# A change to a kernel

A Trainium2 kernel in raw Bass. Each change is traced through the code before it is run; then its result is given, and at the end why.

## The inputs

From the reference program:

~~~python
kernel_name = 'mk_decoder_postln_d1_seqx_r8_4095b5'
~~~

The reference program's inputs, by name, type and shape:

~~~text
x: float32 [64, 128, 128]
ctx_1024: float32 [64, 120, 128]
L0_attn_Wq: float32 [128, 128]
L0_attn_bq: float32 [128]
L0_attn_Wk: float32 [128, 128]
L0_attn_bk: float32 [128]
L0_attn_Wv: float32 [128, 128]
L0_attn_bv: float32 [128]
L0_attn_Wo: float32 [128, 128]
L0_attn_bo: float32 [128]
L0_xattn_ln_m_g: float32 [128]
L0_xattn_ln_m_b: float32 [128]
L0_xattn_ln_l_g: float32 [128]
L0_xattn_ln_l_b: float32 [128]
L0_xattn_Wq: float32 [128, 1024]
L0_xattn_Wkv: float32 [128, 2048]
L0_xattn_Wout: float32 [1024, 128]
L0_ffn_gate_w: float32 [8, 128]
L0_ffn_w_gate: float32 [8, 128, 176]
L0_ffn_w_up: float32 [8, 128, 176]
L0_ffn_w_down: float32 [8, 176, 128]
L0_ffn_sw_gate: float32 [128, 352]
L0_ffn_sw_up: float32 [128, 352]
L0_ffn_sw_down: float32 [352, 128]
~~~

## The kernel

This version passes the check below. Parts that the changes do not touch are left out, as marked.

~~~python
from contextlib import ExitStack
import concourse.bass as bass
from concourse import mybir
F32 = mybir.dt.float32
F32R = mybir.dt.float32r
ALU = mybir.AluOpType
ACT = mybir.ActivationFunctionType
AX = mybir.AxisListType.X
P = 128
EXPERTS = 8
B = 64
S = 128
D = 128
C = 120
H = 16
# ... lines 16 to 24 left out
def pipelined(engine, step, count=B, head=4, tail=4):
# ... lines 26 to 31 left out
class Room:
    def __init__(self, nc, stack, tag):
        self.nc, self.stack, self.tag = nc, stack, tag
    def sbuf(self, name, shape, dtype=F32):
        return self.stack.enter_context(self.nc.sbuf_tensor(f"{self.tag}_{name}", shape, dtype))
    def psum(self, name, shape):
        return self.stack.enter_context(self.nc.psum_tensor(f"{self.tag}_{name}", shape, F32))
    def sem(self, name):
        return self.stack.enter_context(self.nc.semaphore(f"{self.tag}_{name}"))
def constants(nc, ident, tri):
    with ExitStack() as stack:
# ... lines 43 to 46 left out
        def _(pool):
            nc.gpsimd.memset(ident[:], 0.0).then_inc(filled, 1)
            nc.gpsimd.memset(tri[:], 1.0).then_inc(filled, 1)
            pool.wait_ge(filled, 2)
            nc.gpsimd.affine_select(out=ident[:], in_=ident[:], compare_op=ALU.not_equal, fill=1.0, base=0,
# ... lines 52 to 55 left out
class LaterWeights:
    def __init__(self, nc, stack, gains, w_q, w_kv, w_out, gate_w, w_gate, w_up, w_down, sw_gate, sw_up, sw_down):
        room = Room(nc, stack, "w")
        I = w_q.shape[1]
# ... lines 60 to 76 left out
    def load(self, sp):
        gains, w_q, w_kv, w_out, gate_w, w_gate, w_up, w_down, sw_gate, sw_up, sw_down = self.sources
        sp.dma_start(self.wq[:], w_q).then_inc(self.attention_loaded, 16)
        sp.dma_start(self.wkv[:], w_kv).then_inc(self.attention_loaded, 16)
        sp.dma_start(self.wo[:], w_out.rearrange("(j p) d -> p j d", p=P)).then_inc(self.attention_loaded, 16)
        for n, g in enumerate(gains):
            sp.dma_start(self.gain[:, n:n + 1], g.rearrange("(d o) -> d o", o=1)).then_inc(self.gains_loaded, 16)
        sp.dma_start(self.gw_rows[:], gate_w).then_inc(self.gains_loaded, 16)
        for n, (w, sw) in enumerate(((w_gate, sw_gate), (w_up, sw_up))):
            sp.dma_start(self.rows[:, n, 0:self.FE].rearrange("p (e f) -> p e f", f=self.F),
                         w.rearrange("e d f -> d e f")).then_inc(self.mlps_loaded, 16)
            sp.dma_start(self.rows[:, n, self.FE:self.FA], sw).then_inc(self.mlps_loaded, 16)
        half, full = self.F // 2, self.FS // P
        for n in range(2):
            sp.dma_start(self.down[:, :, n, :], w_down[:, n * half:(n + 1) * half, :].rearrange("e f d -> f e d")
                         ).then_inc(self.mlps_loaded, 16)
        sp.dma_start(self.shared_down[:, 0:full, :], sw_down[0:full * P].rearrange("(n p) d -> p n d", p=P)
                     ).then_inc(self.mlps_loaded, 16)
        sp.dma_start(self.shared_down[0:self.FS - full * P, full, :], sw_down[full * P:self.FS]
                     ).then_inc(self.mlps_loaded, 16)
# ... lines 97 to 99 left out
REGION = [per * S + P for per in PER]
BLOCKS = [(2 * per * S + EXPERTS * (P - 1)) // P for per in PER]
FIRST_BLOCK = [sum(BLOCKS[:n]) for n in range(BATCHES + 1)]
TOTAL = FIRST_BLOCK[BATCHES]
SPARE = [blocks - 2 * per * S // P for blocks, per in zip(BLOCKS, PER)]
BATCH_ROWS = [EXPERTS * region + spare * P for region, spare in zip(REGION, SPARE)]
FIRST_ROW = [sum(BATCH_ROWS[:n]) for n in range(BATCHES + 1)]
PER_CLOSE = EXPERTS + max(SPARE)
WIDTH = D + 4
GROUP = 4
TOKENS = GROUP * S
# ... lines 111 to 116 left out
STEPS = 26
RANK_STEP, SLOT_STEP = 17, 19
# ... lines 119 to 121 left out
class Slots:
    def __init__(self, nc, stack, later):
# ... lines 124 to 127 left out
        self.results = nc.dram_tensor("sorted_results", (2 * B * S + BATCHES * PER_CLOSE * P, D), F32, kind="Internal").ap()
        self.turned = nc.dram_tensor("turned_rows", (B // 2, D, 2 * S), F32, kind="Internal").ap()
        raw = later.rows[:].rearrange("p n f -> p (n f)")
        at = 8 * WIDTH
        self.staged = raw[:, 0:at].rearrange("p (b c u w) -> p b c u w", b=2, c=2, u=2)
        self.xT = raw[:, at:at + 4 * S].rearrange("p (b t) -> p b t", b=2)
        at += 4 * S
        longest = max(BLOCKS)
        self.passed = raw[0:1, at:at + longest * EXPERTS]
        at += longest * EXPERTS
        self.over = raw[0:1, at:at + max(PER) * EXPERTS]
        at += max(PER) * EXPERTS
        self.summed = raw[0:1, at:at + EXPERTS * EXPERTS].rearrange("o (e f) -> o e f", f=EXPERTS)
        at += EXPERTS * EXPERTS
        self.upto = raw[0:1, at:at + EXPERTS * EXPERTS].rearrange("o (e f) -> o e f", f=EXPERTS)
        at += EXPERTS * EXPERTS
        self.found = raw[0:1, at:at + 2 * longest].rearrange("o (n k) -> o n k", n=2)
        at += 2 * longest
        self.count, self.needed, self.until, self.skip = (
            raw[0:1, at + n * EXPERTS:at + (n + 1) * EXPERTS] for n in range(4))
# ... lines 148 to 165 left out
        self.before = room.sbuf("before", [P, P], F32R)
# ... lines 167 to 183 left out
        self.logit_psum, self.shifted_ready = room.sem("logit_psum"), room.sem("shifted_ready")
        self.score_ready = room.sem("score_ready")
        self.routed, self.rank_psum = room.sem("routed"), room.sem("rank_psum")
# ... lines 187 to 206 left out
    def scatter(self, pool, n, c, u):
        pool.wait_ge(self.twin_ready, n * 2 + 2)
        pool.wait_ge(self.routed, (n + 1) * STEPS)
        self.nc.gpsimd.indirect_dma_start(self.rows, bass.IndirectOffsetOnAxis(self.slot[:, n % 2, c, u:u + 1], 0),
                                          self.staged[:, n % 2, c, u, :], None).then_inc(self.scattered[n % 2], 16)
    def empty_rows(self, pool, rows, n, k):
        if k == 0:
            self.nc.gpsimd.memset(rows, 0.0).then_inc(self.empty_ready, 1)
        elif k == 1:
            self.nc.gpsimd.iota(self.empty_id[:], [[P, PER_CLOSE]], base=2 * B * S + n * PER_CLOSE * P, channel_multiplier=1
# ... lines 217 to 220 left out
    def turned_rows(self, act, bank, n):
        act.wait_ge(self.xT_psum, n + 1)
        wait(act, self.turned_stored[n % 2], n // 2 * 16)
        self.nc.scalar.copy(self.xT[:, n % 2, :], bank[:, 0:2 * S]).then_inc(self.xT_ready, 1)
    def scores_of(self, act, n):
        act.wait_ge(self.shifted_ready, n + 1)
        wait(act, self.routed, n * STEPS)
        self.nc.scalar.activation(self.score[:], self.shifted[:], ACT.Exp).then_inc(self.score_ready, 1)
    def turn_rows(self, pe, bank, ident, n):
        pe.wait_ge(self.staged_ready, n * 2 + 2)
        for u in range(2):
            last = self.nc.tensor.transpose(bank[:, u * S:(u + 1) * S], self.staged[:, n % 2, 0, u, 0:D], ident[:])
        last.then_inc(self.xT_psum, 1)
    def logits(self, pe, bank, n):
        pe.wait_ge(self.xT_ready, n + 1)
        for u in range(2):
            last = self.nc.tensor.matmul(bank[:, 2 * S + u * EXPERTS:2 * S + (u + 1) * EXPERTS],
                                         self.xT[:, n % 2, u * S:(u + 1) * S], self.gwT[:], start=True, stop=True)
        last.then_inc(self.logit_psum, 1)
    def ranks(self, pe, bank, n):
        pe.wait_ge(self.routed, n * STEPS + RANK_STEP - 1)
        at = 3 * S
        self.nc.tensor.matmul(bank[:, at:at + 3 * EXPERTS], self.ones[:], self.picked[:, 0:3].rearrange("p k e -> p (k e)"),
                              start=True, stop=False)
        self.nc.tensor.matmul(bank[:, at:at + 2 * EXPERTS].rearrange("p (u e) -> p u e", u=2), self.before[:],
                              self.picked[:, 1:4:2], start=False, stop=True).then_inc(self.rank_psum, 1)
    def route(self, dve, bank, n, first_k, end_k):
        v = self.nc.vector
        par = n % 2
        base = self.base[:, batch_of(n)]
        top, z, at, two, den, inv_den, second = (self.col[:, k, :] for k in range(7))
# ... lines 252 to 254 left out
        routed = self.routed
        def across(column):
            return column.unsqueeze(2).broadcast_to([P, 2, EXPERTS])
        logit = bank[:, 2 * S:2 * S + 2 * EXPERTS].rearrange("p (u e) -> p u e", u=2)
        rank = bank[:, 3 * S:3 * S + 2 * EXPERTS].rearrange("p (u e) -> p u e", u=2)
        grown = bank[:, 3 * S + 2 * EXPERTS:3 * S + 3 * EXPERTS]
        for k in range(first_k, end_k):
# ... lines 262 to 267 left out
            wait(dve, routed, n * STEPS + k)
            if k == 0:
                done = v.tensor_reduce(top, logit, AX, ALU.max)
            elif k == 1:
                done = v.tensor_tensor(shifted[:], logit, across(top), ALU.subtract)
                done.then_inc(self.shifted_ready, 1)
                dve.wait_ge(self.shifted_ready, n + 1)
                dve.sem_inc(routed, 1)
# ... lines 276 to 284 left out
            elif k in (6, 12):
                done = v.tensor_reduce(at, order[:], AX, ALU.min)
            elif k in (7, 13):
                done = v.tensor_tensor(chosen[:, k // 13], order[:], across(at), ALU.is_equal)
# ... lines 289 to 322 left out
            done.then_inc(routed, 1)
    def table(self, dve, n, k):
        v = self.nc.vector
        blocks, per, after = BLOCKS[n], PER[n], n * TABLE
# ... lines 327 to 374 left out
    def close_regions(self, sp, rows, n):
        at = FIRST_ROW[n] + EXPERTS * REGION[n]
        sp.dma_start(self.rows[at:at + SPARE[n] * P, :].rearrange("(k p) w -> p k w", p=P),
# ... lines 378 to 385 left out
    def load_all(self, sp, g):
        for n in range(2):
            sp.dma_start(self.all_xT[:, g % 2, n * 2 * S:(n + 1) * 2 * S], self.turned[g * 2 + n]
# ... lines 389 to 392 left out
def linear_attention(nc, X, lat, ident, tri, x, weights, biases, later):
# ... lines 394 to 396 left out
    PAIRS = B // 2
    CHUNKS = (0, 1, 4, 8, 16, 24)
    LOW = 32
    ROWS = 64
    with ExitStack() as stack:
# ... lines 402 to 411 left out
        turned = room.sbuf("turned", [P, 4, S])
# ... lines 413 to 459 left out
        def here(s):
            return there(s, PAIRS)
# ... lines 462 to 464 left out
        def _(sp):
            def load_chunk(n):
                first, end = CHUNKS[n] * 2, (CHUNKS + (PAIRS,))[n + 1] * 2
                sp.dma_start(X[:, first * D:end * D].rearrange("s (b d) -> s b d", d=D),
                             x[first:end].rearrange("b s d -> s b d")).then_inc(x_loaded[n], 16)
            for n, weight in enumerate(weights):
# ... lines 471 to 473 left out
            def step(t, par):
                s5 = t - 5
                if here(s5):
                    sp.wait_ge(nlat_ready, s5 * 2 + 2)
                    sp.dma_start(rows_of(lat, s5, slice(0, S)), nlat[:, 1 - par]).then_inc(lat_stored[1 - par], 16)
                if isinstance(t, int) and t == 5:
                    later.load(sp)
            pipelined(sp, step, PAIRS, 6, 6)
            for par in range(2):
                sp.wait_ge(lat_stored[par], 16 * PAIRS // 2)
        @block.gpsimd
        def _(pool):
# ... lines 486 to 520 left out
            pipelined(pool, step, PAIRS, 6, 4)
        @block.scalar
        def _(act):
# ... lines 524 to 533 left out
            nc.scalar.copy(w[:], ps_t[:]).then_inc(wT_ready, 1)
            def step(t, par):
                s3, s4 = t - 3, t - 4
                if here(t):
                    act.wait_ge(xT_psum, t + 1)
                    nc.scalar.copy(turned[:, 0:2, :], ps_t[:, 0:2 * S]).then_inc(xT_ready, 1)
# ... lines 540 to 557 left out
                if here(s3):
                    act.wait_ge(aT_psum, s3 + 1)
                    nc.scalar.copy(turned[:, 2:4, :], ps_t[:, 2 * S:4 * S]).then_inc(aT_ready, 1)
                if here(t):
# ... lines 562 to 575 left out
                    nc.scalar.copy(v[:, par].rearrange("p u d -> p (u d)"), ps_vy[:, 0:2 * D]).then_inc(v_ready, 1)
            pipelined(act, step, PAIRS, 4, 4)
        @block.vector
        def _(dve):
# ... lines 580 to 639 left out
            pipelined(dve, step, PAIRS, 6, 4)
        @block.tensor
        def _(pe):
            pe.wait_ge(w_loaded, 64)
            for n in range(4):
                last = nc.tensor.transpose(ps_t[:, n * D:(n + 1) * D], w_rows[:, n, :], ident[:])
# ... lines 646 to 651 left out
            def turn_rows(t):
# ... lines 653 to 655 left out
                for u in range(2):
                    last = nc.tensor.transpose(ps_t[:, u * S:(u + 1) * S], X[:, (t * 2 + u) * D:(t * 2 + u + 1) * D],
                                               ident[:])
                last.then_inc(xT_psum, 1)
            turn_rows(0)
            def step(t, par):
# ... lines 662 to 670 left out
                if here(s3):
                    pe.wait_ge(att_ready, s3 + 1)
                    wait(pe, aT_ready, s3)
                    for u in range(2):
                        last = nc.tensor.transpose(ps_t[:, (2 + u) * S:(3 + u) * S],
                                                   att[:, u].rearrange("p h e -> p (h e)"), ident[:])
# ... lines 677 to 713 left out
            pipelined(pe, step, PAIRS, 4, 4)
def split_product(nc, out, stationary, moving, first=True, last=True):
    nc.tensor.matmul(out, stationary[0], moving[1], start=first, stop=False)
    nc.tensor.matmul(out, stationary[1], moving[0], start=False, stop=False)
    return nc.tensor.matmul(out, stationary[0], moving[0], start=False, stop=last)
def cross_attention(nc, X, lat, ctx, ident, tri, later, slots):
    DH = 64
    I = H * DH
    K = C + S
    KT = K // 2
    PAIRS = H // 2
    UNITS = 2 * PAIRS
# ... lines 726 to 736 stand in the diff
        wq, wkv, wo, gain = later.wq, later.wkv, later.wo, later.gain
        M_part = [room.sbuf(f"M_{n}", [P, H, D], F32R) for n in ("hi", "lo")]
        wv_part = [room.sbuf(f"wv_{n}", [P, I], F32R) for n in ("hi", "lo")]
        nk = room.sbuf("nk", [KT, 2, 2, 2, D])
        kT_full = room.sbuf("kT_full", [P, 2, K])
        kT_part = [room.sbuf(f"kT_{n}", [P, 2, 2, K], F32R) for n in ("hi", "lo")]
        G_part = [room.sbuf(f"G_{n}", [P, 2, 2, 2, S], F32R) for n in ("hi", "lo")]
        V = room.sbuf("V", [KT, 2, 2, 2, I // 2])
        nmax = room.sbuf("nmax", [P, RINGS, 2])
        total = room.sbuf("total", [P, RINGS, 2])
        inv = room.sbuf("inv", [P, RINGS, 2])
        prob = room.sbuf("prob", [P, RINGS, 2, K])
        probT = room.sbuf("probT", [P, 2 * GANG, 2, 2, S])
        wqT = probT[:, 0:2].rearrange("p a h t q -> p (a h t) q")
        wkT = probT[:, 2:4].rearrange("p a h t q -> p (a h t) q")
        outT = room.sbuf("outT", [P, GANGS, 2, 2, S])
        stat = room.sbuf("stat", [P, 2, 6])
        hsum, mom, half, gwT, ids, index = slots.hsum, slots.mom, slots.half, slots.gwT, slots.ids, slots.index
        before, ones, picked = slots.before, slots.ones, slots.picked
# ... lines 756 to 759 left out
        ps_S = room.psum("ps_S", [P, BANKS, 512])
        ps_T = room.psum("ps_T", [P, 2, 512])
        ps_O = room.psum("ps_O", [P, 512])
# ... lines 763 to 765 left out
        staged_ready, routed, mom_ready = slots.staged_ready, slots.routed, slots.mom_ready
        part_ready = room.sem("part_ready")
        ctx_loaded = [room.sem(f"ctx_loaded{n}") for n in range(2)]
        lat_loaded = [room.sem(f"lat_loaded{n}") for n in range(2)]
# ... lines 770 to 774 left out
        kT_psum, kT_ready = room.sem("kT_psum"), room.sem("kT_ready")
        kT_hi_ready, kT_lo_ready = room.sem("kT_hi_ready"), room.sem("kT_lo_ready")
        G_psum, G_hi_ready, G_lo_ready = room.sem("G_psum"), room.sem("G_hi_ready"), room.sem("G_lo_ready")
        V_psum, V_ready = room.sem("V_psum"), room.sem("V_ready")
        S_psum, max_ready, exp_ready = room.sem("S_psum"), room.sem("max_ready"), room.sem("exp_ready")
        inv_ready, prob_ready = room.sem("inv_ready"), room.sem("prob_ready")
        T_psum, probT_ready, O_psum = room.sem("T_psum"), room.sem("probT_ready"), room.sem("O_psum")
        outT_ready, y_psum = room.sem("outT_ready"), room.sem("y_psum")
        sum_ready, stat_ready = room.sem("sum_ready"), room.sem("stat_ready")
        block = stack.enter_context(nc.Block())
        def rounds(engine, body):
            for r in range(ROUNDS):
                body(r, r % 2)
        def later_round(r):
            return not isinstance(r, int) or r > 0
        @block.sync
        def _(sp):
            def load(b, par):
                pair = bass.ds(b, 2)
                sp.dma_start(nk[0:C, par, :, 0, :], ctx[pair].rearrange("b s d -> s b d")).then_inc(ctx_loaded[par], 16)
                sp.dma_start(nk[C:KT, par, :, 0, :], lat[pair, 0:KT - C, :].rearrange("b s d -> s b d")
                             ).then_inc(lat_loaded[par], 16)
                sp.dma_start(nk[:, par, :, 1, :], lat[pair, KT - C:S, :].rearrange("b s d -> s b d")
                             ).then_inc(lat_loaded[par], 16)
            load(0, 0)
            load(2, 1)
            for r in range(2, ROUNDS):
                sp.wait_ge(kT_psum, r - 1)
                load(r * 2, r % 2)
                if r > 2:
                    slots.store_turned(sp, r - 3)
                if r == MADE + 2:
                    sp.wait_ge(slots.empty_ready, 3)
# ... lines 808 to 815 stand in the diff
            for n in range(2):
                sp.wait_ge(slots.scattered[n], FIRST[1] // 4 * 64)
            for q in range(LOADS):
                slots.load_rows(sp, q)
            for g in range(2):
                sp.wait_ge(slots.turned_stored[g], 32)
# ... lines 822 to 829 stand in the diff
            pool.wait_ge(set_ready, 1)
            def keys_hi(n, par):
                wait_apart(pool, set_ready, (kT_ready, n + 1))
                nc.gpsimd.tensor_copy(kT_part[0][:, par], kT_full[:]).then_inc(kT_hi_ready, 1)
            def keys_lo(n, par):
                pool.wait_ge(kT_hi_ready, n + 1)
                nc.gpsimd.tensor_tensor(kT_part[1][:, par], kT_full[:], kT_part[0][:, par].bitcast(F32), ALU.subtract
                                        ).then_inc(kT_lo_ready, 1)
            def context_deviation(n):
# ... lines 839 to 858 left out
                else:
                    e = slice((k - 2) * half_e, (k - 1) * half_e)
                    pool.wait_ge(part_ready, n * 5 + 2)
                    nc.gpsimd.tensor_tensor(later.gate_up[1][:, e, n, :], raw[:, e, :],
                                            later.gate_up[0][:, e, n, :].bitcast(F32), ALU.subtract).then_inc(part_ready, 1)
            def weights(n, k):
                pool.wait_ge(inv_ready, n + 1)
                nc.gpsimd.tensor_tensor(prob[:, k], prob[:, k], inv[:, k].unsqueeze(2).broadcast_to([P, 2, K]), ALU.mult
                                        ).then_inc(prob_ready, 1)
# ... lines 868 to 874 stand in the diff
                        slots.deviation(pool, r - 1)
                    if s in (5, 8) and r:
# ... lines 877 to 885 stand in the diff
                    if s == 10 and r:
# ... lines 887 to 895 stand in the diff
            nc.gpsimd.iota(ids[:], [[B * S, 2], [S, B]], base=0, channel_multiplier=1).then_inc(set_ready, 1)
            nc.gpsimd.iota(slots.number_i[:], [[1, max(BLOCKS)]], base=0, channel_multiplier=0).then_inc(set_ready, 1)
            nc.gpsimd.memset(ones[:].bitcast(F32), 1.0).then_inc(set_ready, 1)
            nc.gpsimd.memset(picked[:].bitcast(F32), 0.0).then_inc(set_ready, 1)
            for e in range(EXPERTS):
                nc.gpsimd.memset(index[:, e:e + 1], float(e)).then_inc(set_ready, 1)
                for n in range(BATCHES):
                    nc.gpsimd.memset(slots.base[:, n, e:e + 1], float(FIRST_ROW[n] + e * REGION[n])).then_inc(set_ready, 1)
            nc.gpsimd.tensor_tensor(before[:], tri[:], ident[:], ALU.subtract).then_inc(set_ready, 1)
# ... lines 905 to 911 left out
            for k in range(2):
                weights(k, k)
            rounds(pool, body)
            for u in range(2):
                slots.scatter(pool, ROUNDS - 3, 1, u)
            pool.wait_ge(part_ready, 10)
            pool.wait_ge(slots.X_ready, ROUNDS - 1)
        @block.scalar
        def _(act):
            act.wait_ge(later.attention_loaded, 48)
            nc.scalar.copy(wv_part[0][:], wkv[:, I:2 * I]).then_inc(wv_hi_ready, 1)
            for n in range(4):
                act.wait_ge(wT_psum, n + 1)
                dst = (wqT, wkT)[n // 2]
                nc.scalar.copy(dst[:, n % 2 * 4:n % 2 * 4 + 4, :], ps_S[:, n % 2, :]).then_inc(wT_ready, 1)
            for n in range(4):
                act.wait_ge(M_psum, n + 1)
                nc.scalar.mul(M_part[0][:, n // 2 * 8 + n % 2:n // 2 * 8 + n % 2 + 7:2, :], ps_T[:, n % 2, :],
                              DH ** -0.5).then_inc(M_hi_ready, 1)
            def G_hi(n, pair):
                act.wait_ge(G_psum, n + 1)
                nc.scalar.copy(G_part[0][:, pair], ps_G[:]).then_inc(G_hi_ready, 1)
            def exponentials(n, k):
                act.wait_ge(max_ready, n + 1)
                for h in range(2):
                    nc.scalar.activation(prob[:, k, h, :], ps_S[:, n % BANKS, h * K:(h + 1) * K], ACT.Exp,
# ... lines 938 to 961 stand in the diff
        def _(dve):
            dve.wait_ge(later.gains_loaded, 80)
            def keys(n):
                dve.wait_ge(kT_psum, n + 1)
                wait(dve, kT_lo_ready, n)
                rows = ps_V[:, 0:2 * K].rearrange("p (u k) -> p u k", u=2)
                nc.vector.tensor_scalar(kT_full[:, :, 0:C], rows[:, :, 0:C], gain[:, 0:1], gain[:, 1:2], ALU.mult, ALU.add)
                nc.vector.tensor_scalar(kT_full[:, :, C:K], rows[:, :, C:K], gain[:, 2:3], gain[:, 3:4], ALU.mult, ALU.add
                                        ).then_inc(kT_ready, 1)
            def context_moments(n, par):
                wait_apart(dve, later.gains_loaded, (ctx_loaded[par], landed(n, par)), (ctx_ready, n * 2))
# ... lines 973 to 977 left out
            def G_lo(n, pair):
                dve.wait_ge(G_hi_ready, n + 1)
                nc.vector.tensor_tensor(G_part[1][:, pair].rearrange("p h u q -> p (h u q)"), ps_G[:],
                                        G_part[0][:, pair].bitcast(F32).rearrange("p h u q -> p (h u q)"), ALU.subtract
                                        ).then_inc(G_lo_ready, 1)
            def V_copy(n, hf, u, tile):
                dve.wait_ge(V_psum, n + 1)
                nc.vector.tensor_copy(V[:, hf, u, tile, :], ps_V[0:KT, :]).then_inc(V_ready, 1)
            def out_copy(n, g):
                dve.wait_ge(O_psum, n + 1)
                nc.vector.tensor_copy(outT[:, g].rearrange("p j u q -> p (j u q)"), ps_O[:]).then_inc(outT_ready, 1)
            def maxima(n, k):
                dve.wait_ge(S_psum, n + 1)
                nc.vector.tensor_reduce(nmax[:, k, :], ps_S[:, n % BANKS, 0:2 * K].rearrange("p (h k) -> p h k", h=2), AX,
                                        ALU.max, negate=True).then_inc(max_ready, 1)
            def inverse(n, k):
                dve.wait_ge(exp_ready, n * 2 + 2)
                nc.vector.reciprocal(inv[:, k, :], total[:, k, :]).then_inc(inv_ready, 1)
            def residual(r):
                dve.wait_ge(y_psum, r + 1)
                wait(dve, staged_ready, r * 2)
                nc.vector.tensor_tensor(hsum[:].rearrange("p u d -> p (u d)"), ps_V[:, 0:2 * D],
                                        X[:, bass.ds(r * 2 * D, 2 * D)], ALU.add).then_inc(sum_ready, 1)
                dve.wait_ge(sum_ready, r + 1)
                for u in range(2):
                    nc.vector.bn_stats(stat[:, u, :], hsum[:, u, :]).then_inc(stat_ready, 1)
                for u in range(2):
                    wait_apart(dve, later.gains_loaded, (stat_ready, r * 2 + u + 1))
# ... lines 1006 to 1037 stand in the diff
                dve.wait_ge(M_hi_ready, n + 1)
                heads = slice(n // 2 * 8 + n % 2, n // 2 * 8 + n % 2 + 7, 2)
                nc.vector.scalar_tensor_tensor(M_part[1][:, heads, :], ps_T[:, n % 2, :].rearrange("p (h d) -> p h d", h=4),
                                               DH ** -0.5, M_part[0][:, heads, :].bitcast(F32), ALU.mult, ALU.subtract
                                               ).then_inc(M_lo_ready, 1)
            context_moments(0, 0)
            dve.wait_ge(wv_hi_ready, 1)
            nc.vector.tensor_tensor(wv_part[1][:], wkv[:, I:2 * I], wv_part[0][:].bitcast(F32), ALU.subtract
                                    ).then_inc(wv_lo_ready, 1)
            M_lo(0)
            M_lo(1)
            keys(0)
            M_lo(2)
            M_lo(3)
            context_moments(1, 1)
            for k in range(4):
                V_copy(k, 0, k // 2, k % 2)
                if k < 2:
                    G_lo(k, k)
            maxima(0, 0)
# ... lines 1058 to 1064 stand in the diff
            residual(ROUNDS - 1)
        @block.tensor
        def _(pe):
            def keys(n, par):
                pe.wait_ge(ctx_ready, n * 2 + 2)
                pe.wait_ge(lat_loaded[par], (n - par) * 16 + 32)
                for u in range(2):
                    for tile in range(2):
                        at = u * K + tile * KT
                        last = nc.tensor.transpose(ps_V[:, at:at + KT], nk[:, par, u, tile, :], ident[0:KT, 0:KT])
                last.then_inc(kT_psum, 1)
            pe.wait_ge(later.attention_loaded, 48)
            for n in range(4):
# ... lines 1078 to 1080 left out
                for j in range(4):
                    jj = n % 2 * 4 + j
                    last = nc.tensor.transpose(ps_S[:, n % 2, j * D:(j + 1) * D], src[:, jj * D:(jj + 1) * D], ident[:])
                last.then_inc(wT_psum, 1)
            pe.wait_ge(wT_ready, 4)
            for n in range(4):
                if n == 2:
                    keys(0, 0)
# ... lines 1089 to 1091 left out
                for j in range(4):
                    jj = n // 2 * 4 + j
                    last = nc.tensor.matmul(ps_T[:, n % 2, j * D:(j + 1) * D], wqT[odd:odd + DH, jj, :],
# ... lines 1095 to 1099 left out
            nc.tensor.transpose(ps_O[:, 0:EXPERTS], later.gw_rows[:], ident[0:EXPERTS, 0:EXPERTS]).then_inc(wT_psum, 1)
# ... lines 1101 to 1107 left out
            def make_V(keys_par, hf, u, tile):
                split_product(nc, ps_V[0:KT, :], [k[:, keys_par, u, tile * KT:(tile + 1) * KT] for k in kT_part],
                              [w[:, hf * 512:(hf + 1) * 512] for w in wv_part]).then_inc(V_psum, 1)
            def scores(k, u, keys_par, pair):
                for h in range(2):
                    last = split_product(nc, ps_S[:, k, h * K:(h + 1) * K], [g[:, pair, h, u, :] for g in G_part],
                                         [t[:, keys_par, u, :] for t in kT_part])
                last.then_inc(S_psum, 1)
            def output(r):
                pe.wait_ge(outT_ready, r * GANGS + GANGS)
                for u in range(2):
                    for j in range(PAIRS):
                        last = nc.tensor.matmul(ps_V[:, u * D:(u + 1) * D], outT[:, j // 2, j % 2, u, :], wo[:, j, :],
                                                start=(j == 0), stop=(j == PAIRS - 1))
                last.then_inc(y_psum, 1)
            def weighted_values(g):
                half = g % 2 * GANG
                for k in range(GANG):
                    j, u = g * 2 + k // 2, k % 2
                    for tile in range(2):
                        for h in range(2):
                            last = nc.tensor.matmul(ps_O[h * DH:(h + 1) * DH, k * S:(k + 1) * S],
                                                    V[:, j // 4, u, tile, (j % 4 * 2 + h) * DH:(j % 4 * 2 + h + 1) * DH],
                                                    probT[0:KT, half + k, h, tile, :], start=(tile == 0), stop=(tile == 1))
                last.then_inc(O_psum, 1)
            def gang_output(n):
                r, g = n // GANGS, n % GANGS
                pe.wait_ge(probT_ready, n * GANG + GANG)
                if g % 2 == 0:
                    pe.wait_ge(V_ready, r * 8 + 4 + g * 2)
                wait(pe, outT_ready, n)
# ... lines 1139 to 1195 stand in the diff
                    pe.wait_ge(V_ready, k)
                make_V(0, 0, k // 2, k % 2)
                if k < 2:
                    if k:
                        pe.wait_ge(G_lo_ready, k)
                    make_G(k, 0, k)
            pe.wait_ge(G_lo_ready, 2)
            scores(0, 0, 0, 0)
# ... lines 1204 to 1212 stand in the diff
    HALF = F // 2
    LAST = B // 2 - 1
    SENDS = 2
    BACKS = 5
    DEEP = 4
    NS = -(-FS // P)
    PIECES = 8
    SHARED_FROM = 8
    LATE = 2
    LATE_FROM = TOTAL + 1
# ... lines 1223 to 1228 left out
    ROUTE_LAST = {0: (LAST - 1, RANK_STEP, SLOT_STEP), 1: (LAST - 1, SLOT_STEP, STEPS), 2: (LAST, 0, 2), 4: (LAST, 2, 9),
                  5: (LAST, 9, RANK_STEP), 7: (LAST, RANK_STEP, 22), 8: (LAST, 22, STEPS)}
    rows_of = [min(P, FS - n * P) for n in range(NS)]
    with ExitStack() as stack:
# ... lines 1233 to 1280 left out
        def load_back(engine, g, c):
            wait(engine, sum_ready, g - BACKS + 1)
            at = c * B * S + g * TOKENS
            engine.dma_start(back[:, g % BACKS, c], slots.results[at:at + TOKENS, :].rearrange("(b s) d -> s b d", s=S)
# ... lines 1285 to 1386 left out
        def _(act):
            def hi(i):
                act.wait_ge(x_psum, i + 1)
                wait(act, gu_psum, i - 1)
                nc.scalar.copy(xT_part[0][:, i % 2, :], ps_x[:, 0:P]).then_inc(hi_ready, 1)
# ... lines 1392 to 1395 left out
            def turn(i):
                act.wait_ge(h_psum, i + 1)
                wait(act, y_psum, i - 1)
                nc.scalar.copy(hT[:, i % 2, :], ps_h[0:HALF, 0:2 * P]).then_inc(hT_ready, 1)
            def all_hi(g):
                act.wait_ge(all_loaded[g % 2], (g // 2 + 1) * 32)
                wait(act, up_psum, (g - 1) * NS)
                nc.scalar.copy(all_part[0][:, g % 2, :], all_xT[:, g % 2, :]).then_inc(all_hi_ready, 1)
# ... lines 1404 to 1444 left out
        def _(dve):
# ... lines 1446 to 1500 left out
            for t in range(STEPS_ALL):
# ... lines 1502 to 1516 left out
                if t in ROUTE_LAST:
                    slots.route(dve, ps_s, *ROUTE_LAST[t])
                if 0 <= t - TABLE_AT < TABLE:
                    slots.table(dve, 1, t - TABLE_AT)
# ... lines 1521 to 1530 left out
        def _(pe):
            def turn_rows(i):
                pe.wait_ge(rows_loaded[i // SET % LOADS], through(i // SET, LOADS))
                wait(pe, lo_ready, i)
                nc.tensor.transpose(ps_x[:, 0:P], x_rows[:, i % RING, 0:D], ident[:]).then_inc(x_psum, 1)
# ... lines 1536 to 1541 left out
            def turn_hidden(i):
                pe.wait_ge(hidden_ready, i + 1)
                wait(pe, hT_ready, i)
                for n in range(2):
                    at = n * P
                    last = nc.tensor.transpose(ps_h[0:HALF, at:at + P], hidden[:, i % 2, n * HALF:(n + 1) * HALF], ident[:])
# ... lines 1548 to 1556 left out
            def shared(g, k):
# ... lines 1558 to 1568 left out
                elif k < NS + GROUP:
                    q = k - NS
                    if q == 0:
                        if g == 0:
                            pe.wait_ge(slots.routed, LAST * STEPS + SLOT_STEP)
                        pe.wait_ge(all_hidden_ready, (g + 1) * NS)
                        wait(pe, added, g)
                    for n in range(NS):
                        rows = rows_of[n]
                        last = nc.tensor.matmul(ps_s[:, q * D:(q + 1) * D], all_hidden[0:rows, g % 2, n, q * S:(q + 1) * S],
# ... lines 1579 to 1583 left out
            for t in range(STEPS_ALL):
# ... lines 1585 to 1588 left out
                if t == 0:
                    slots.ranks(pe, ps_s, LAST - 1)
                if t == 1:
                    pe.wait_ge(slots.routed, (LAST - 1) * STEPS + SLOT_STEP)
                    slots.turn_rows(pe, ps_s, ident, LAST)
                if t == 2:
                    slots.logits(pe, ps_s, LAST)
                if t == 6:
                    slots.ranks(pe, ps_s, LAST)
# ... lines 1598 to 1608 left out
def decoder(nc, x, ctx, Wq, bq, Wk, bk, Wv, bv, Wo, bo, m_g, m_b, l_g, l_b, xWq, xWkv, xWout,
            gate_w, w_gate, w_up, w_down, sw_gate, sw_up, sw_down, out):
    lat = nc.dram_tensor("latents", (B, S, D), F32, kind="Internal").ap()
    with ExitStack() as stack:
        X = stack.enter_context(nc.sbuf_tensor("X", [P, B * D], F32))
        ident = stack.enter_context(nc.sbuf_tensor("ident", [P, P], F32))
# ... lines 1615 to 1617 left out
        constants(nc, ident, tri)
        linear_attention(nc, X, lat, ident, tri, x, (Wq, Wk, Wv, Wo), (bq, bk, bv, bo), later)
        slots = Slots(nc, stack, later)
        cross_attention(nc, X, lat, ctx, ident, tri, later, slots)
        experts(nc, X, ident, later, slots, out)
# ... lines 1623 to 1626 left out
def kernel(**inputs):
# ... lines 1628 to 1636 left out
    args.append(nc.dram_tensor("out_dram", (B, S, D), F32, kind="ExternalOutput").ap())
# ... lines 1638 to 1640 left out
~~~

## The check

Each version is built for the chip and then run in the instruction-level simulator with its race detector on. The run must end, and the outputs must be finite and agree with the reference within bounds. A version can fail by a data race, a semaphore race, a deadlock, NaN or inf, wrong values, a read of memory that it has not written, or a refusal by the build. The simulator fills memory that was never written with NaN and refuses most reads of bytes that still belong to an earlier tile.

## Change 1, to the kernel above

~~~diff
--- before.py
+++ after.py
@@ -726,11 +726,13 @@
     ROUNDS = B // 2
     RINGS = 4
     BANKS = 3
-    LEAD = 3
+    LEAD = 4
+    ALL = ROUNDS * UNITS
     GANG = 4
     GANGS = UNITS // GANG
     SETS = 6 + (BATCHES + 1) * EXPERTS
     MADE = FIRST[1] // 2 + 2
+    FINAL = ROUNDS - 1
     U32 = mybir.dt.uint32
     with ExitStack() as stack:
         room = Room(nc, stack, "x")
@@ -808,8 +810,6 @@
                     sp.wait_ge(slots.table_ready, 2)
                     slots.close_regions(sp, slots.empty, 0)
             for par in range(2):
-                sp.wait_ge(kT_psum, ROUNDS - 1 + par)
-                load(par * 2, par)
                 slots.store_turned(sp, ROUNDS - 3 + par)
             sp.wait_ge(slots.tails_stored[0], (EXPERTS + 1) * 16)
             sp.wait_ge(slots.table_ready, TABLE)
@@ -822,8 +822,8 @@
             for g in range(2):
                 slots.load_all(sp, g)
             for par in range(2):
-                sp.wait_ge(ctx_loaded[par], (ROUNDS // 2 + 1) * 16)
-                sp.wait_ge(lat_loaded[par], (ROUNDS // 2 + 1) * 32)
+                sp.wait_ge(ctx_loaded[par], ROUNDS // 2 * 16)
+                sp.wait_ge(lat_loaded[par], ROUNDS // 2 * 32)
         @block.gpsimd
         def _(pool):
             nc.gpsimd.memset(half[:], -0.5).then_inc(set_ready, 1)
@@ -868,7 +868,8 @@
             def body(r, par):
                 unit = r * UNITS
                 for s in range(UNITS):
-                    weights(unit + s + 2, (s + 2) % RINGS)
+                    if unit + s + 2 < ROUNDS * UNITS:
+                        weights(unit + s + 2, (s + 2) % RINGS)
                     if s in (1, 3) and r > 2:
                         slots.scatter(pool, r - 3, 1, s // 2)
                     if s == 4 and r:
@@ -877,9 +878,9 @@
                         slots.normalise(pool, r - 1, s // 8)
                     if s > 13 and r > 1:
                         slots.scatter(pool, r - 2, 0, s - 14)
-                    if s == 6:
+                    if s == 6 and r < FINAL:
                         keys_hi(r + 1, 1 - par)
-                    if s == 7:
+                    if s == 7 and r < FINAL:
                         keys_lo(r + 1, 1 - par)
                     if s == 9 and r:
                         slots.keep(pool, X, r - 1)
@@ -887,9 +888,9 @@
                         slots.twin(pool, r - 1)
                     if r == 2 and s in (0, 2, 6):
                         slots.empty_rows(pool, slots.empty, 0, s // 2 if s < 6 else 2)
-                    if s == 11:
+                    if s == 11 and r + 1 < FINAL:
                         context_deviation(r + 2)
-                    if s in (12, 13):
+                    if s in (12, 13) and r + 1 < FINAL:
                         normalise_context(r + 2, par, s - 12)
                     if s < 10 and r == 0:
                         split_weights(s // 5, s % 5)
@@ -938,24 +939,27 @@
                                          bias=nmax[:, k, h:h + 1], accum_out=total[:, k, h:h + 1]).then_inc(exp_ready, 1)
             def body(r, par):
                 unit = r * UNITS
-                for s in range(UNITS):
-                    exponentials(unit + s + 2, (s + 2) % RINGS)
-                    if s == 10 and r:
+                for j in range(PAIRS):
+                    if j == 5 and r:
                         if r == 1:
                             act.wait_ge(part_ready, 10)
                         slots.turned_rows(act, ps_O, r - 1)
-                    if s == 12 and r:
+                    for s in (2 * j, 2 * j + 1):
+                        act.wait_ge(T_psum, unit + s + 1)
+                        nc.scalar.copy(probT[0:KT, s % (2 * GANG)], ps_T[0:KT, s % 2, :]).then_inc(probT_ready, 1)
+                    if j == 6 and r:
                         slots.scores_of(act, r - 1)
-                    act.wait_ge(T_psum, unit + s + 1)
-                    nc.scalar.copy(probT[0:KT, s % (2 * GANG)], ps_T[0:KT, s % 2, :]).then_inc(probT_ready, 1)
-                    if s % 2 == 0:
-                        ahead = s // 2 + 3
-                        G_hi(r * PAIRS + ahead, ahead % 2)
+                    if unit + 2 * j + LEAD < ALL:
+                        exponentials(unit + 2 * j + LEAD, 2 * j % RINGS)
+                    if r < FINAL or j + 3 < PAIRS:
+                        G_hi(r * PAIRS + j + 3, (j + 3) % 2)
+                    if unit + 2 * j + LEAD < ALL:
+                        exponentials(unit + 2 * j + 1 + LEAD, (2 * j + 1) % RINGS)
             act.wait_ge(wT_psum, 5)
             nc.scalar.copy(gwT[:], ps_O[:, 0:EXPERTS]).then_inc(wT_ready, 1)
             for j in range(3):
                 G_hi(j, j % 2)
-            for k in range(2):
+            for k in range(4):
                 exponentials(k, k)
             rounds(act, body)
         @block.vector
@@ -1006,32 +1010,40 @@
                     nc.vector.bn_aggr(mom[:, u, :], stat[:, u, :]).then_inc(mom_ready, 1)
             def body(r, par):
                 unit = r * UNITS
-                for s in range(UNITS):
-                    j = s // 2
-                    if s == 0 and later_round(r):
+                for j in range(PAIRS):
+                    s = 2 * j
+                    if j == 0 and r:
                         V_copy(r * 8 + 3, 0, 1, 1)
-                    if s and s % 2 == 0:
+                    if j and (r < FINAL or j < 5):
                         k = j - 1
                         V_copy(r * 8 + 4 + k, 1 - k // 4, k % 4 // 2, k % 2)
-                    if s == 5:
+                    if unit + s + 3 < ALL:
+                        inverse(unit + s + 3, (s + 3) % RINGS)
+                    routing(r, s)
+                    if j == 2 and r < FINAL:
                         keys(r + 1)
-                    if s % 2:
+                    if j == 1 and r:
+                        residual(r - 1)
+                    if unit + s + LEAD < ALL:
+                        maxima(unit + s + LEAD, s % RINGS)
+                        maxima(unit + s + 1 + LEAD, (s + 1) % RINGS)
+                    if j % 2 == 0 and (j or r):
+                        out_copy(r * GANGS + j // 2 - 1, (j // 2 - 1) % GANGS)
+                    if r < FINAL or j + 3 < PAIRS:
                         G_lo(r * PAIRS + j + 3, (j + 3) % 2)
-                    if s % GANG == 1 and (s > 1 or later_round(r)):
-                        out_copy(r * GANGS + s // GANG - 1, (s // GANG - 1) % GANGS)
-                    if s == 3 and later_round(r):
-                        residual(r - 1)
-                    if r and s in ROUTE:
-                        slots.route(dve, ps_O, r - 1, *ROUTE[s])
-                    if r > 1 and s in ROUTE_LATE:
-                        slots.route(dve, ps_O, r - 2, *ROUTE_LATE[s])
-                    if r == MADE:
-                        for k in (s,) if s < 13 else (s * 2 - 13, s * 2 - 12):
-                            slots.table(dve, 0, k)
-                    maxima(unit + s + LEAD, (s + LEAD) % RINGS)
-                    inverse(unit + s + 2, (s + 2) % RINGS)
-                    if s == 7:
+                    if unit + s + LEAD < ALL:
+                        inverse(unit + s + LEAD, s % RINGS)
+                    if j == 3 and r + 1 < FINAL:
                         context_moments(r + 2, par)
+                    routing(r, s + 1)
+            def routing(r, s):
+                if r and s in ROUTE:
+                    slots.route(dve, ps_O, r - 1, *ROUTE[s])
+                if r > 1 and s in ROUTE_LATE:
+                    slots.route(dve, ps_O, r - 2, *ROUTE_LATE[s])
+                if r == MADE:
+                    for k in (s,) if s < 13 else (s * 2 - 13, s * 2 - 12):
+                        slots.table(dve, 0, k)
             ROUTE = {11: (0, 2), 13: (2, 6), 14: (6, 11), 15: (11, 17)}
             ROUTE_LATE = {3: (RANK_STEP, SLOT_STEP), 6: (SLOT_STEP, 22), 8: (22, STEPS)}
             def M_lo(n):
@@ -1058,7 +1070,8 @@
             maxima(1, 1)
             G_lo(2, 0)
             maxima(2, 2)
-            for k in range(2):
+            maxima(3, 3)
+            for k in range(3):
                 inverse(k, k)
             rounds(dve, body)
             out_copy(ROUNDS * GANGS - 1, GANGS - 1)
@@ -1139,57 +1152,58 @@
                 weighted_values(g)
             def body(r, par):
                 unit = r * UNITS
-                for s in range(UNITS):
-                    j, u = s // 2, s % 2
-                    if s == 10 and r:
+                for j in range(PAIRS):
+                    first = unit + 2 * j
+                    if j == 5 and r:
                         pe.wait_ge(outT_ready, r * GANGS + 2)
                         slots.turn_rows(pe, ps_O, ident, r - 1)
-                    if s == 11 and r:
-                        slots.logits(pe, ps_O, r - 1)
-                    pe.wait_ge(prob_ready, unit + s + 1)
-                    if unit + s > 1:
-                        pe.wait_ge(probT_ready, unit + s - 1)
-                    for h in range(2):
-                        for tile in range(2):
-                            at = (h * 2 + tile) * S
-                            last = nc.tensor.transpose(ps_T[0:KT, s % 2, at:at + S], prob[:, s % RINGS, h, tile * KT:(tile + 1) * KT],
-                                                       ident[:])
-                    last.then_inc(T_psum, 1)
-                    ahead = (s + LEAD) // 2
-                    if u:
+                    for s in (2 * j, 2 * j + 1):
+                        pe.wait_ge(prob_ready, unit + s + 1)
+                        if unit + s > 1:
+                            pe.wait_ge(probT_ready, unit + s - 1)
+                        for h in range(2):
+                            for tile in range(2):
+                                at = (h * 2 + tile) * S
+                                last = nc.tensor.transpose(ps_T[0:KT, s % 2, at:at + S],
+                                                           prob[:, s % RINGS, h, tile * KT:(tile + 1) * KT], ident[:])
+                        last.then_inc(T_psum, 1)
+                    if j == 2 and r < FINAL:
+                        pe.wait_ge(V_ready, r * 8 + 4 + 2)
+                        keys(r + 1, 1 - par)
+                    if j == 1 and r:
+                        pe.wait_ge(V_ready, r * 8 + 5)
+                        output(r - 1)
+                    ahead = j + 2
+                    if r < FINAL or ahead < PAIRS:
                         pe.wait_ge(G_lo_ready, r * PAIRS + ahead + 1)
-                    scores((unit + s + LEAD) % BANKS, (s + LEAD) % 2, par if ahead < PAIRS else 1 - par, ahead % 2)
-                    if u == 0:
-                        ahead = j + 3
-                        pe.wait_ge(G_lo_ready, r * PAIRS + ahead)
-                        if s == 10:
+                        for s in (2 * j, 2 * j + 1):
+                            scores((unit + s + LEAD) % BANKS, s % 2, par if ahead < PAIRS else 1 - par, ahead % 2)
+                    ahead = j + 3
+                    if r < FINAL or ahead < PAIRS:
+                        if j == 5:
                             pe.wait_ge(kT_lo_ready, r + 2)
                         make_G(ahead % 2, par if ahead < PAIRS else 1 - par, ahead % PAIRS)
-                    if s == 2 and later_round(r):
-                        pe.wait_ge(V_ready, r * 8 + 5)
-                        output(r - 1)
-                    if s == 4:
-                        pe.wait_ge(V_ready, r * 8 + 4 + 2)
-                        keys(r + 1, 1 - par)
-                    if u:
-                        if s == 3 and later_round(r):
+                    if j == 5 and r:
+                        slots.logits(pe, ps_O, r - 1)
+                    if j % 2 == 0 and first:
+                        if j == 6 and r:
+                            pe.wait_ge(slots.shifted_ready, r)
+                        if j == 2 and r > 1:
+                            pe.wait_ge(routed, (r - 2) * STEPS + SLOT_STEP)
+                        gang_output(r * GANGS + j // 2 - 1)
+                    if j == 1 and r > 1:
+                        pe.wait_ge(outT_ready, r * GANGS)
+                        slots.ranks(pe, ps_O, r - 2)
+                    if r < FINAL or j < 4:
+                        if j == 1 and r:
                             pe.wait_ge(sum_ready, r)
-                        elif s == 5:
+                        elif j == 2 and r < FINAL:
                             pe.wait_ge(kT_ready, r + 2)
                         else:
                             pe.wait_ge(V_ready, r * 8 + 4 + j)
-                        if s == 9:
+                        if j == 4:
                             pe.wait_ge(kT_lo_ready, r + 2)
                         make_V(par if j < 4 else 1 - par, 1 - j // 4, j % 4 // 2, j % 2)
-                    if s % GANG == 0 and unit + s:
-                        if s == 12 and r:
-                            pe.wait_ge(slots.shifted_ready, r)
-                        if s == 4 and r > 1:
-                            pe.wait_ge(routed, (r - 2) * STEPS + SLOT_STEP)
-                        gang_output(r * GANGS + s // GANG - 1)
-                    if s == 2 and r > 1:
-                        pe.wait_ge(outT_ready, r * GANGS)
-                        slots.ranks(pe, ps_O, r - 2)
             pe.wait_ge(kT_lo_ready, 1)
             for k in range(4):
                 if k:
@@ -1204,9 +1218,11 @@
             scores(1, 1, 0, 0)
             make_G(0, 0, 2)
             scores(2, 0, 0, 1)
+            pe.wait_ge(exp_ready, 2)
+            scores(0, 1, 0, 1)
             rounds(pe, body)
             gang_output(ROUNDS * GANGS - 1)
-            pe.wait_ge(V_ready, ROUNDS * 8 + 3)
+            pe.wait_ge(V_ready, ROUNDS * 8)
             output(ROUNDS - 1)
 def experts(nc, X, ident, later, slots, out):
     F, FS = later.F, later.FS
~~~

### Trace

1. The hunks in order.
- Constants: LEAD 3 to 4, ALL = ROUNDS*UNITS = 32*16 = 512, FINAL = 31; BANKS stays 3 and RINGS 4.
- sync: the two extra loads into `nk` go, with their `kT_psum` waits; the end waits drop to `ROUNDS // 2` increments.
- gpsimd: guards on `weights`, `keys_hi`, `keys_lo`, `context_deviation`, `normalise_context`.
- scalar: the loop goes by pairs: two probT copies, one exponential, G_hi, one exponential; the prologue makes four exponentials.
- vector: the loop goes by pairs with `routing` factored out; an added `maxima(3, 3)`; three inverses in the prologue.
- tensor: the loop goes by pairs; scores run four units ahead in three banks of `ps_S`; the prologue adds scores for unit 3 after `exp_ready` 2; the closing V wait is ROUNDS*8.

2. Loads. `load(r * 2, r % 2)` runs for r = 2..31 and two loads precede it, so each parity gets 16 loads: `ctx_loaded` ends at 256 and `lat_loaded` at 512. The new waits are 16*16 and 16*32. `keys(r + 1)` runs for r < 31, so the last is 31, and `context_moments(r + 2)` under `r + 1 < FINAL` stops at 31 too. Nothing waits for round 32. Closed.

3. V counts. The prologue makes indices 0..2 as copies plus index 3 in `j == 0 and r` or the prologue (`for k in range(4)`). In round 31, copies run for j = 0 (index 251) and j = 1..4 (252..255), so 256 in all. `pe.wait_ge(V_ready, ROUNDS * 8)` asks for 256. `make_V` in round 31 runs for j < 4, which produces those four. Gang 2 asks for 31*8+8 = 256, met at j = 4 for use at j = 6. Counts agree.

4. Prob ring of four. Exponential 2j+4 overwrites the slot of unit 2j. ACT has waited `T_psum, unit + s + 1` for s = 2j and 2j+1 first, so the transposes that read the slot are complete. `inv` slot: `inverse(s + 4)` waits for exponential s+4, which waits `T_psum`, behind `prob_ready` of unit s. `nmax`: `maxima(unit+s+4)` follows `inverse(unit+s+3)`, which waits for the exponentials up to s+3, so readers of slot s are done; `maxima(unit+s+5)` replaces slot s+1, also covered. Closed.

5. Does the pair order deadlock? Middle trip, r = 5, j = 3 (unit 80, s = 6). PE needs `prob_ready` 88, i.e. inverse 87: issued by DVE at j = 2 as `inverse(unit + s + 3)` = 80+4+3. That needs exponential 87, which ACT issues at the end of j = 2. The scores need `G_lo_ready` 5*8+6 = 46, i.e. G_lo(45), issued at j = 2. At j = 2 `keys(6)` on DVE waits for PE's transposes, which need `V_ready` 46, the second of that round's copies, issued before it in the same trip. `residual(4)` at j = 1 waits for `output(4)`, which needs `V_ready` 45, copied just before. At j = 5 ACT's `turned_rows` waits for transposes that PE issues before anything else in that trip. At j = 6 the `shifted_ready` wait is met by the route at s = 11, which ends DVE's j = 5. No cycle appears in the printed lines; lines 1101 to 1107, which hold `make_G`, are left out.

6. `ps_V` and `ps_O` reuse. At j = 1 `make_V` waits `sum_ready, r`, after the residual has read the output; at j = 2 it waits `kT_ready`, after the keys are read, and in round 31, where no keys are made, the else branch waits V_ready 254. In `ps_O`, `turn_rows` waits `outT_ready` for two gangs, `logits` follows `xT_ready`, gang 2 follows `shifted_ready`, `ranks` follows the last gang's `outT_ready`, and gang 0 follows SLOT_STEP. Closed as far as the lines show.

7. `ps_S`, three banks with a lead of four. Unit n overwrites unit n-3. In trip j the scores write units 2j+4 and 2j+5, over 2j+1 and 2j+2. The first is covered: `pe.wait_ge(prob_ready, unit + s + 1)` with s = 2j+1 requires weights 2j+1, so inverse 2j+1, so both exponentials of 2j+1. What covers the reader of unit 2j+2? prob_ready at 2j+2 says nothing about it.

8. The remaining candidate is `pe.wait_ge(G_lo_ready, r * PAIRS + ahead + 1)` with ahead = j+2. G_lo(j+2) waits `G_hi_ready`, and in trip j-1 ACT issues `exponentials(unit + 2*(j-1) + 4)` = unit 2j+2, then `G_hi(... j + 2)`. ScalarE is strict FIFO by the Trainium skill's TensorE page, so G_hi's completion stands behind that exponential. For round r ≥ 1, j = 0: G_lo(8r+2) comes from trip 7 of round r-1, where exponential 16r+2 also precedes G_hi(8r+2). So the steady state is covered.

9. First trip, r = 0, j = 0. Here G index 2 comes from the prologue. ACT runs `for j in range(3): G_hi(j, j % 2)` and only then `for k in range(4): exponentials(k, k)`. G_hi(2) therefore precedes exponential 2, and `G_lo_ready` ≥ 3 carries nothing about it. The scores of s = 1 go to bank (0+1+4)%3 = 2, the bank of unit 2, written by `scores(2, 0, 0, 1)` and read by exponential 2 as `ps_S[:, 2 % 3, ...]`.

10. Could another wait close it? PE's waits from the prologue on: `exp_ready` 2 (unit 0 only), `prob_ready` 1 and 2, `G_lo_ready` 3. The `probT_ready` wait is skipped, since `unit + s > 1` is false for 0 and 1. `prob_ready` 2 comes from weights(1), which waits `inv_ready` 2, from inverse(1), which waits `exp_ready` 4: exponentials 0 and 1. Exponential 2 makes counts 5 and 6, which only inverse(2) awaits, and its weights(2) makes `prob_ready` 3, first awaited in trip j = 1. `scores` and `split_product` are fully printed and hold no wait. DVE's maxima(2) is safe, standing before inverse(0) in its queue.

11. So the matmuls of unit 5 write bank 2 on all partitions with nothing ordering them after ACT's read of that bank. In time the exponential likely ends first, since weights, transposes and unit 4's matmuls lie between, but no semaphore says so. The Trainium skill's PSUM page makes this a bank to be guarded by semaphore.

12. Weighing: loads, V counts, rings and waits close. The one open place is exponential 2 against unit 5's scores in the first trip, an unordered PSUM read and write that a race detector should report. Values would probably be right, so the forecast is a data race.

Verdict before the run: it fails with a data race (chance of passing: 13 in 100).

### Result

The version failed with a data race.

~~~text
PsumBankConflict: PSUM bank conflict (core 0): PE WRITE(x_ps_S) and the earlier Activation READ(x_ps_S) both use PSUM bank 2, partitions 0-31, and nothing orders them: the earlier instruction is Activation instruction #474 and engine PE is only synchronized with Activation instructions through #472.
Prior Instruction I-6685 : ACT Activation out=[dt.float32@x_prob_set+1240:[[1984, 128], [1, 248]], dt.float32@x_total_set+5:[[8, 128], [1, 1]]] in=[dt.float32@x_ps_S_set+1272:[[1536, 128], [1, 248]], dt.float32@x_nmax_set+5:[[8, 128], [1, 1]], 1, 0] func=ActivationFunctionType.Exp  update:S[x_exp_ready]++1
Current Instruction I-16101 :  PE Matmult out=[dt.float32@x_ps_S_set+1024:[[1536, 128], [1, 248]]] in=[dt.float32r@x_kT_lo_set+248:[[992, 128], [1, 248]], dt.float32r@x_G_hi_set+128:[[1024, 128], [1, 128]]] start_tensor_calc=True stop_tensor_calc=False tile_size=(128, 128) tile_position=(0, 0) 
~~~

## Trying a fix

Steps 9 to 11 found it: Activation #474 is the second exponential of unit 2, reading `ps_S` bank 2, and PE, synchronized only through #472, starts unit 5's scores there. A repair must put exponential 2, `exp_ready` 6, before them; the printed steady trips already have `G_lo_ready` ordering this.

~~~diff
--- before.py
+++ after.py
@@ -1221,4 +1221,5 @@
             pe.wait_ge(exp_ready, 2)
             scores(0, 1, 0, 1)
+            pe.wait_ge(exp_ready, 6)
             rounds(pe, body)
             gang_output(ROUNDS * GANGS - 1)
~~~

Three units give six increments of `exp_ready`, so unit 5 now follows both reads of unit 2. No cycle arises: exponential 2 needs maxima 2 and unit 2's scores, all issued before the wait. Unit 4 keeps `prob_ready` 2 and later trips keep `G_lo_ready`. The remaining risk is a second fault in the reordered trips or in left-out lines; the printed counts of V, G, inverses and routing agree. Chance of passing: 82 in 100.

The patched version passed the check.

The pass confirms that exponential 2 was the missing order and that, in the simulator, the other trips hold without a further wait; the patched version was not run on a chip. The patch cures the fault and keeps the lead of four. Standing before `rounds(pe, body)`, it also holds back the first transposes and unit 4's scores, which did not need `exp_ready` 6, so that overlap is given up once. No other printed place needs mending.

## Why change 1 failed

With the old `LEAD = 3`, step n wrote unit n+3's scores into unit n's own bank, and `pe.wait_ge(prob_ready, unit + s + 1)` for that same unit n protected its reader.

The deciding rule is the one on the Trainium skill's PSUM page: accesses by two engines to one bank and quadrant need a semaphore. On a chip an overlap raises `PSUM_COLLISION` and spoils the read. Whether these two would overlap was not run.

The trace in hindsight. The forecast was right. Steps 9 and 10 decided it, and the message bears out their count of `exp_ready` 4.

Two slips in step 5 leave its conclusion standing. It says of exponential 87 "which ACT issues at the end of j = 2"; with unit 80, trip j = 1 issues 86 and 87, and j = 2 issues 88 and 89. It calls the copy behind `V_ready` 46 "the second of that round's copies"; DVE copies indices 43, 44 and 45 in trips 0, 1 and 2, so it is the third. Step 3 is muddled over index 3: the prologue's `range(4)` makes indices 0 to 3.

The pass settles the deadlock doubt for the simulator, left-out `make_G` included. It also agrees with step 8: the patched version adds no wait inside the trips, and in every trip after the first that writes scores `G_lo_ready` orders unit 2j+2's exponential before unit 2j+5's scores.

To carry over. When a producer's lead over a ring of PSUM banks grows past the number of banks, name the unit whose bank is overwritten and find a wait that covers that unit's reader, first in the opening trip, where prologue order may lack the chain that holds later.
